# Row-matrix building split between GpSimd and ScalarE, RS transposes moved into the first t1 pass, and output-store tracking reworked over three semaphores

A Trainium2 kernel in raw Bass, reviewed for correctness before it was run.

## The reference

~~~python
import numpy as np
import jax
import jax.numpy as jnp
def _softmax(x, axis=-1):
    return jax.nn.softmax(x, axis=axis)
def _gelu(x):
    return jax.nn.gelu(x, approximate=True)
def _silu(x):
    return jax.nn.silu(x)
def _sigmoid(x):
    return jax.nn.sigmoid(x)
def _layernorm(x, axis=-1, eps=1e-05):
    m = jnp.mean(x, axis=axis, keepdims=True)
    v = jnp.var(x, axis=axis, keepdims=True)
    return (x - m) / jnp.sqrt(v + eps)
def _scatter_add(tgt, idx, src, axis=0):
    return tgt.at[idx].add(src)
def _segment_sum(src, seg, n):
    return jax.ops.segment_sum(src, seg, n)
kernel_name = 'mk_conv_seq_d2_conv_nchw16_r2_a29974'
def setup_inputs(seed: int=0):
    np.random.seed(seed)
    _w = jnp.asarray
    def _rec_inputs():
        import jax
        import jax.numpy as jnp
        _gk = jax.random.key(seed)
        x = -7.109e-05 + 0.9999 * jax.random.normal(jax.random.fold_in(_gk, 1), (1, 16, 1024, 1024), jnp.float32)
        return x
    x = _rec_inputs()
    def _L0_conv_setup():
        import jax, jax.numpy as jnp
        import numpy as np
        B, H, T, S = (1, 16, 1024, 1024)
        G, I = (1, 2)
        M = H // G
        key = jax.random.key(seed)
        ks = jax.random.split(key, 8)
        scale = 0.02
        return {'inputs': jax.random.normal(ks[0], (B, H, T, S), dtype=jnp.float32), 'w': jax.random.normal(ks[1], (G, M, M), dtype=jnp.float32) * scale, 'qw1': jax.random.normal(ks[2], (B, T, G, I, M), dtype=jnp.float32) * scale, 'qw2': jax.random.normal(ks[3], (B, T, G, I, M), dtype=jnp.float32) * scale, 'kw1': jax.random.normal(ks[4], (B, S, G, I, M), dtype=jnp.float32) * scale, 'kw2': jax.random.normal(ks[5], (B, S, G, I, M), dtype=jnp.float32) * scale, 'qdd': jax.random.normal(ks[6], (B, T, G, M), dtype=jnp.float32) * scale, 'kdd': jax.random.normal(ks[7], (B, S, G, M), dtype=jnp.float32) * scale}
    _L0_conv_all = _L0_conv_setup()
    _L0_conv_in = {k: v for k, v in _L0_conv_all.items() if k in ('w', 'qw1', 'qw2', 'kw1', 'kw2', 'qdd', 'kdd')}
    del _L0_conv_all
    def _L1_conv_setup():
        import jax, jax.numpy as jnp
        import numpy as np
        B, H, T, S = (1, 16, 1024, 1024)
        G, I = (1, 2)
        M = H // G
        key = jax.random.key(seed)
        ks = jax.random.split(key, 8)
        scale = 0.02
        return {'inputs': jax.random.normal(ks[0], (B, H, T, S), dtype=jnp.float32), 'w': jax.random.normal(ks[1], (G, M, M), dtype=jnp.float32) * scale, 'qw1': jax.random.normal(ks[2], (B, T, G, I, M), dtype=jnp.float32) * scale, 'qw2': jax.random.normal(ks[3], (B, T, G, I, M), dtype=jnp.float32) * scale, 'kw1': jax.random.normal(ks[4], (B, S, G, I, M), dtype=jnp.float32) * scale, 'kw2': jax.random.normal(ks[5], (B, S, G, I, M), dtype=jnp.float32) * scale, 'qdd': jax.random.normal(ks[6], (B, T, G, M), dtype=jnp.float32) * scale, 'kdd': jax.random.normal(ks[7], (B, S, G, M), dtype=jnp.float32) * scale}
    _L1_conv_all = _L1_conv_setup()
    _L1_conv_in = {k: v for k, v in _L1_conv_all.items() if k in ('w', 'qw1', 'qw2', 'kw1', 'kw2', 'qdd', 'kdd')}
    del _L1_conv_all
    return {'x': x, 'L0_conv_w': _L0_conv_in['w'], 'L0_conv_qw1': _L0_conv_in['qw1'], 'L0_conv_qw2': _L0_conv_in['qw2'], 'L0_conv_kw1': _L0_conv_in['kw1'], 'L0_conv_kw2': _L0_conv_in['kw2'], 'L0_conv_qdd': _L0_conv_in['qdd'], 'L0_conv_kdd': _L0_conv_in['kdd'], 'L1_conv_w': _L1_conv_in['w'], 'L1_conv_qw1': _L1_conv_in['qw1'], 'L1_conv_qw2': _L1_conv_in['qw2'], 'L1_conv_kw1': _L1_conv_in['kw1'], 'L1_conv_kw2': _L1_conv_in['kw2'], 'L1_conv_qdd': _L1_conv_in['qdd'], 'L1_conv_kdd': _L1_conv_in['kdd']}
def reference(x, L0_conv_w, L0_conv_qw1, L0_conv_qw2, L0_conv_kw1, L0_conv_kw2, L0_conv_qdd, L0_conv_kdd, L1_conv_w, L1_conv_qw1, L1_conv_qw2, L1_conv_kw1, L1_conv_kw2, L1_conv_qdd, L1_conv_kdd):
    import jax
    import jax.numpy as jnp
    def _L0_conv_ref(inputs, w, qw1, qw2, kw1, kw2, qdd, kdd):
        import jax, jax.numpy as jnp
        import numpy as np
        B, H, T, S = (1, 16, 1024, 1024)
        G, I = (1, 2)
        M = H // G
        b, h, t, s = inputs.shape
        x = inputs.reshape(b, G, h // G, t, s)
        wI = w + jnp.eye(w.shape[-1], dtype=w.dtype)
        ret = jnp.einsum('BGMTS,GMN->BGNTS', x, wI)
        hq = jnp.einsum('BGMTS,BTGIM->BGITS', x, qw1)
        ret = ret + jnp.einsum('BGITS,BTGIM->BGMTS', hq, qw2)
        hk = jnp.einsum('BGMTS,BSGIM->BGITS', x, kw1)
        ret = ret + jnp.einsum('BGITS,BSGIM->BGMTS', hk, kw2)
        ret = ret + x * qdd.transpose(0, 2, 3, 1)[:, :, :, :, None]
        ret = ret + x * kdd.transpose(0, 2, 3, 1)[:, :, :, None, :]
        return ret.reshape(b, h, t, s)
    def _L1_conv_ref(inputs, w, qw1, qw2, kw1, kw2, qdd, kdd):
        import jax, jax.numpy as jnp
        import numpy as np
        B, H, T, S = (1, 16, 1024, 1024)
        G, I = (1, 2)
        M = H // G
        b, h, t, s = inputs.shape
        x = inputs.reshape(b, G, h // G, t, s)
        wI = w + jnp.eye(w.shape[-1], dtype=w.dtype)
        ret = jnp.einsum('BGMTS,GMN->BGNTS', x, wI)
        hq = jnp.einsum('BGMTS,BTGIM->BGITS', x, qw1)
        ret = ret + jnp.einsum('BGITS,BTGIM->BGMTS', hq, qw2)
        hk = jnp.einsum('BGMTS,BSGIM->BGITS', x, kw1)
        ret = ret + jnp.einsum('BGITS,BSGIM->BGMTS', hk, kw2)
        ret = ret + x * qdd.transpose(0, 2, 3, 1)[:, :, :, :, None]
        ret = ret + x * kdd.transpose(0, 2, 3, 1)[:, :, :, None, :]
        return ret.reshape(b, h, t, s)
    def _gn(v, G=8, eps=1e-05):
        B_, C_, H_, W_ = v.shape
        g = v.reshape(B_, G, C_ // G, H_, W_)
        m = jnp.mean(g, axis=(2, 3, 4), keepdims=True)
        s = jnp.var(g, axis=(2, 3, 4), keepdims=True)
        return ((g - m) / jnp.sqrt(s + eps)).reshape(v.shape)
    def _ln_c(v, eps=1e-06):
        m = jnp.mean(v, axis=1, keepdims=True)
        s = jnp.var(v, axis=1, keepdims=True)
        return (v - m) / jnp.sqrt(s + eps)
    def _ln_t(v, eps=1e-05):
        m = jnp.mean(v, axis=-1, keepdims=True)
        s = jnp.var(v, axis=-1, keepdims=True)
        return (v - m) / jnp.sqrt(s + eps)
    def _to_tokens(v):
        B_, C_, H_, W_ = v.shape
        return v.reshape(B_, C_, H_ * W_).transpose(0, 2, 1)
    def _from_tokens(t, like):
        B_, C_, H_, W_ = like.shape
        return t.transpose(0, 2, 1).reshape(B_, C_, H_, W_)
    x = _L0_conv_ref(x, L0_conv_w, L0_conv_qw1, L0_conv_qw2, L0_conv_kw1, L0_conv_kw2, L0_conv_qdd, L0_conv_kdd)
    x = _L1_conv_ref(x, L1_conv_w, L1_conv_qw1, L1_conv_qw2, L1_conv_kw1, L1_conv_kw2, L1_conv_qdd, L1_conv_kdd)
    return x
_drawn_inputs = setup_inputs
def setup_inputs(seed=0):
    import zlib
    import numpy as np
    out = dict(_drawn_inputs(seed))
    spreads = {}
    factors = {'L0_conv_qw1': 8.0,
     'L0_conv_qw2': 8.0,
     'L0_conv_kw1': 8.0,
     'L0_conv_kw2': 8.0,
     'L0_conv_qdd': 2.851,
     'L0_conv_kdd': 2.847,
     'L1_conv_qw1': 8.0,
     'L1_conv_qw2': 8.0,
     'L1_conv_kw1': 8.0,
     'L1_conv_kw2': 8.0,
     'L1_conv_qdd': 2.851,
     'L1_conv_kdd': 2.847}
    for name, (base, spread) in spreads.items():
        noise = np.random.default_rng([zlib.crc32(name.encode()), seed]).standard_normal(out[name].shape)
        drawn = base * np.exp(spread * noise) if base else spread * noise
        out[name] = jnp.asarray(drawn.astype(out[name].dtype))
    for name, factor in factors.items():
        out[name] = (out[name] * factor).astype(out[name].dtype)
    return out
~~~

## The kernel before

This version passed the check below.

~~~python
import concourse.bass as bass
from concourse import mybir
from contextlib import ExitStack
P = 128
CH = 16
SPLIT = P // CH
T, S = 1024, 1024
COLS = S // SPLIT
ROWS = 128
BLOCKS = T // ROWS
RANK = 2
LAYERS = 2
GRP = 4
GROUPS = ROWS // GRP
RING = 4
B_SLOTS = 2
AHEAD = B_SLOTS - 1
LAG = 2
CHUNK = RING * GRP
CHUNKS = ROWS // CHUNK
SLOTS = 4
PARAMS = 2 * RANK * CH + CH
BEFORE_R = GROUPS - 2 * RING - LAG
EARLY = AHEAD + 1
DMA = 16
AT_TURNS = (1, 3)
TBANKS = CH // GRP
def cross_conv_kernel(nc, x, row_params, col_params, w, out):
    f32 = mybir.dt.float32
    ALU = mybir.AluOpType
    ACT = mybir.ActivationFunctionType
    ctx = ExitStack()
    with ctx:
        def sb(name, shape):
            return ctx.enter_context(nc.sbuf_tensor(name, shape, f32))
        def sem(name):
            return ctx.enter_context(nc.semaphore(name))
        X = sb("X", [P, ROWS + CHUNK, COLS])
        Y = sb("Y", [P, ROWS + CHUNK, COLS])
        OUT = sb("OUT", [P, SLOTS, CHUNK, COLS])
        RT = [sb(f"RT{l}", [P, ROWS, CH]) for l in range(LAYERS)]
        RS = [sb(f"RS{l}", [P, COLS, CH]) for l in range(LAYERS)]
        WA = sb("WA", [P, RING, GRP, SPLIT, CH])
        WB = sb("WB", [P, B_SLOTS, GRP, SPLIT, CH])
        ident = sb("ident", [P, P])
        mask = sb("mask", [P, SPLIT])
        QP = sb("QP", [P, LAYERS, PARAMS])
        scratch = OUT[:, :, :, :].rearrange("p a b c -> p (a b c)")
        area = SPLIT * CH * CH
        behind = X[:, ROWS:ROWS + CHUNK, :].rearrange("p a b -> p (a b)")
        def part(start, size, of=scratch):
            return of[:, start:start + size]
        AT = [part(l * area, area).rearrange("t (p c n) -> t p c n", p=SPLIT, c=CH) for l in range(LAYERS)]
        AS = [part((1 + l) * area, area).rearrange("s (p c n) -> s p c n", p=SPLIT, c=CH) for l in range(LAYERS)]
        ASTMP = part((1 + LAYERS) * area, area).rearrange("s (p c n) -> s p c n", p=SPLIT, c=CH)
        PROD = part(LAYERS * area, RANK * CH * CH).rearrange("t (i c n) -> t i c n", i=RANK, c=CH)
        KP = [part(l * SPLIT * PARAMS, SPLIT * PARAMS, behind).rearrange("s (p v) -> s p v", p=SPLIT)
              for l in range(LAYERS)]
        WI = [part(LAYERS * SPLIT * PARAMS + l * CH * CH, CH * CH, behind)
              .rearrange("s (c n) -> s c n", c=CH) for l in range(LAYERS)]
        PA = [ctx.enter_context(nc.psum_tensor(f"PA{i}", [P, GRP, P], f32)) for i in range(RING)]
        PB = [ctx.enter_context(nc.psum_tensor(f"PB{i}", [P, GRP, P], f32)) for i in range(RING)]
        x_loaded = [sem(f"x_loaded{j}") for j in range(CHUNKS)]
        q_loaded = sem("q_loaded")
        k_loaded = sem("k_loaded")
        consts_ready = sem("consts_ready")
        pool_step = sem("pool_step")
        dve_step = sem("dve_step")
        at_step = sem("at_step")
        at_ready = sem("at_ready")
        as_ready = sem("as_ready")
        r_full = sem("r_full")
        r_done = sem("r_done")
        wa_ready = sem("wa_ready")
        wb_ready = sem("wb_ready")
        a_full = sem("a_full")
        a_done = sem("a_done")
        b_full = sem("b_full")
        b_done = sem("b_done")
        stored = [sem(f"stored{b}") for b in range(2)]
        def before_t1(k):
            return 2 * GROUPS * k
        def before_s2(k):
            return 2 * GROUPS * k + GROUPS
        def before_s1(k):
            return 2 * GROUPS * k
        def before_t2(k):
            return 2 * GROUPS * k + GROUPS
        def before_r(k):
            return TBANKS + LAYERS * TBANKS + LAYERS * TBANKS * k
        def place(k):
            return CHUNK * (k % 2), ROWS * (k % 2)
        def chunk_at(k, j):
            return CHUNK * j if j else place(k)[1]
        def t2_chunk_at(o):
            return (o + 1) % CHUNKS
        def stores_of(k, o, half):
            starts = ((0, 4), (2, 6, 7))[half]
            return DMA * SPLIT * (len(starts) * k + sum(start < o - o % 2 for start in starts))
        def t2_before_t1(g):
            return min(GROUPS, 2 * (g + 1) if g < RING else g + RING + 3)
        def first(k):
            return isinstance(k, int) and k == 0
        def columns(buf, k, s):
            return buf[:, bass.ds(place(k)[0], ROWS), bass.ds(s, GRP)].rearrange("p t s -> p s t")
        def rows(buf, t):
            return buf[:, bass.ds(t, GRP), :]
        def spread(engine, dst, compact, at, ready):
            r = compact[:, bass.ds(at, GRP), :].unsqueeze(2).broadcast_to([P, GRP, SPLIT, CH])
            m = mask[:, :].unsqueeze(1).unsqueeze(3).broadcast_to([P, GRP, SPLIT, CH])
            engine.tensor_tensor(dst, r, m, ALU.mult).then_inc(ready, 1)
        block = ctx.enter_context(nc.Block())
        @block.sync
        def _(sp):
            def load_rows(l, k):
                w1, w2, dd = row_params[l]
                for src, at, size in ((w1, 0, RANK * CH), (w2, RANK * CH, RANK * CH), (dd, 2 * RANK * CH, CH)):
                    sp.dma_start(QP[:, l, at:at + size], src[bass.ds(k * ROWS, ROWS), :]).then_inc(q_loaded, DMA)
            def load_x(k, j):
                for p in range(SPLIT):
                    sp.dma_start(X[CH * p:CH * (p + 1), bass.ds(chunk_at(k, j), CHUNK), :],
                                 x[:, bass.ds(k * ROWS + CHUNK * j, CHUNK), COLS * p:COLS * (p + 1)]
                                 ).then_inc(x_loaded[j], DMA)
            def store(k, o, chunks):
                slot = o % SLOTS
                for p in range(SPLIT):
                    sp.dma_start(out[:, bass.ds(k * ROWS + CHUNK * t2_chunk_at(o), CHUNK * chunks),
                                     COLS * p:COLS * (p + 1)],
                                 OUT[CH * p:CH * (p + 1), slot:slot + chunks, :, :].rearrange(
                                     "c h t s -> c (h t) s")).then_inc(stored[slot // 2], DMA)
            def block_steps(k, loads, load_ahead):
                for o in range(CHUNKS):
                    sp.wait_ge(b_done, before_t2(k) + RING * (o + 1))
                    if loads and o + 1 < CHUNKS:
                        load_x(k + 1, o + 1)
                    if o >= CHUNKS - 2:
                        store(k, o, 1)
                    elif o % 2:
                        store(k, o - 1, 2)
                if loads:
                    sp.wait_ge(at_ready, 1 + LAYERS * (k + 1))
                    load_rows(1, k + 1)
                    load_rows(0, (k + 2) % BLOCKS)
                if load_ahead:
                    load_x(k + 2, 0)
            load_rows(0, 0)
            for j in range(CHUNKS):
                load_x(0, j)
            sp.wait_ge(at_ready, 1)
            load_rows(1, 0)
            load_rows(0, 1)
            sp.wait_ge(as_ready, LAYERS)
            sp.wait_ge(a_full, RING)
            load_x(1, 0)
            with sp.Fori(0, BLOCKS - 2) as k:
                block_steps(k, True, True)
            block_steps(BLOCKS - 2, True, False)
            block_steps(BLOCKS - 1, False, False)
            for half in range(2):
                sp.wait_ge(stored[half], stores_of(BLOCKS, 0, half))
        @block.gpsimd
        def _(pool):
            nc.gpsimd.memset(ident[:, :], 0.0).then_inc(pool_step, 1)
            nc.gpsimd.memset(mask[:, :], 1.0).then_inc(pool_step, 1)
            pool.wait_ge(pool_step, 2)
            nc.gpsimd.affine_select(out=ident[:, :], in_=ident[:, :], compare_op=ALU.not_equal, fill=1.0,
                                    base=0, pattern=[[-1, P]], channel_multiplier=1).then_inc(consts_ready, 1)
            nc.gpsimd.affine_select(out=mask[:, :], in_=mask[:, :], compare_op=ALU.is_ge, fill=0.0,
                                    base=0, pattern=[[-CH, SPLIT]], channel_multiplier=1).then_inc(pool_step, 1)
            pool.wait_ge(pool_step, 3)
            nc.gpsimd.affine_select(out=mask[:, :], in_=mask[:, :], compare_op=ALU.is_ge, fill=0.0,
                                    base=CH - 1, pattern=[[CH, SPLIT]], channel_multiplier=-1
                                    ).then_inc(consts_ready, 1)
            pool.wait_ge(consts_ready, 2)
            def row_matrices(l, before):
                shape = [P, CH, CH]
                q1, q2 = ([QP[:, l, (RANK * j + i) * CH:(RANK * j + i + 1) * CH] for i in range(RANK)]
                          for j in range(2))
                for i in range(RANK):
                    nc.gpsimd.tensor_tensor(PROD[:, i], q1[i].unsqueeze(2).broadcast_to(shape),
                                            q2[i].unsqueeze(1).broadcast_to(shape), ALU.mult).then_inc(at_step, 1)
                pool.wait_ge(at_step, before + RANK)
                diagonal = PROD[:, 0].rearrange("t c n -> t (c n)")[:, 0:CH * CH:CH + 1]
                nc.gpsimd.tensor_tensor(diagonal, diagonal, QP[:, l, 2 * RANK * CH:PARAMS], ALU.add
                                        ).then_inc(at_step, 1)
                pool.wait_ge(at_step, before + RANK + 1)
                wide = [P, SPLIT, CH * CH]
                flat = [PROD[:, i].rearrange("t c n -> t (c n)").unsqueeze(1).broadcast_to(wide) for i in range(RANK)]
                nc.gpsimd.tensor_tensor(AT[l].rearrange("t p c n -> t p (c n)"), flat[0], flat[1], ALU.add
                                        ).then_inc(at_ready, 1)
            def row_matrices_of(k, l):
                steps = RANK + 1
                n = (1, 0).index(l)
                pool.wait_ge(q_loaded, DMA * 3 * (1 + LAYERS) + DMA * 3 * LAYERS * k)
                if first(k):
                    pool.wait_ge(r_full, before_r(0))
                else:
                    for half in range(2):
                        pool.wait_ge(stored[half], stores_of(k, 0, half))
                pool.wait_ge(at_ready, 1 + n + LAYERS * k)
                row_matrices(l, steps * (1 + n) + steps * LAYERS * k)
            pool.wait_ge(q_loaded, DMA * 3)
            row_matrices(0, 0)
            pool.wait_ge(r_done, TBANKS)
            for i in range(RING):
                spread(nc.gpsimd, WA[:, i], RT[0], GRP * i, wa_ready)
            with pool.Fori(1, GROUPS // RING) as it:
                for i in range(RING):
                    pool.wait_ge(a_full, RING * it + i - RING + 1)
                    spread(nc.gpsimd, WA[:, i], RT[0], GRP * (RING * it + i), wa_ready)
            def phase(compact, before, start, end, copied):
                with pool.Fori(start, end) as it:
                    pool.wait_ge(r_done, copied)
                    for i in range(RING):
                        pool.wait_ge(a_full, before + RING * it + i - RING + 1)
                        spread(nc.gpsimd, WA[:, i], compact, GRP * (RING * it + i), wa_ready)
            def s2_weights(k):
                phase(RS[1], before_s2(k), 0, AT_TURNS[0], before_r(k))
                row_matrices_of(k, 1)
                phase(RS[1], before_s2(k), *AT_TURNS, before_r(k))
                row_matrices_of(k, 0)
                phase(RS[1], before_s2(k), AT_TURNS[1], GROUPS // RING, before_r(k))
            def t1_weights(k):
                phase(RT[0], before_t1(k), 0, GROUPS // RING, before_r(k))
            s2_weights(0)
            t1_weights(1)
            with pool.Fori(1, BLOCKS - 1) as k:
                s2_weights(k)
                t1_weights(k + 1)
            s2_weights(BLOCKS - 1)
            for g in range(RING):
                pool.wait_ge(a_full, before_t1(BLOCKS) + g - RING + 1)
                spread(nc.gpsimd, WA[:, g], RT[1], CHUNK * t2_chunk_at(0) + GRP * g, wa_ready)
            for o in range(1, CHUNKS):
                for i in range(RING):
                    pool.wait_ge(b_full, before_t2(BLOCKS - 1) + RING * (o - 1) + i + 1)
                    spread(nc.gpsimd, WA[:, i], RT[1], CHUNK * t2_chunk_at(o) + GRP * i, wa_ready)
        @block.scalar
        def _(act):
            for l in range(LAYERS):
                w1, w2, dd = col_params[l]
                for src, at, size in ((w1, 0, RANK * CH), (w2, RANK * CH, RANK * CH), (dd, 2 * RANK * CH, CH)):
                    act.dma_start(KP[l][:, :, at:at + size], src.rearrange("(p s) v -> s p v", p=SPLIT)
                                  ).then_inc(k_loaded, DMA)
                act.dma_start(WI[l], w[l].unsqueeze(0).broadcast_to([P, CH, CH])).then_inc(k_loaded, DMA)
            def copy_compact(dst, before):
                for i in range(TBANKS):
                    act.wait_ge(r_full, before + i + 1)
                    nc.scalar.activation(dst[:, :, :].rearrange("p t n -> p n t")[:, GRP * i:GRP * (i + 1), :],
                                         PA[i][:, :, :], ACT.Copy).then_inc(r_done, 1)
            def t1_copies(k):
                for i in range(RING):
                    act.wait_ge(a_full, before_t1(k) + i + 1)
                    nc.scalar.activation(rows(Y, chunk_at(k, 0) + GRP * i), PA[i][:, :, :], ACT.Copy
                                         ).then_inc(a_done, 1)
                with act.Fori(1, CHUNKS) as j:
                    for i in range(RING):
                        act.wait_ge(a_full, before_t1(k) + RING * j + i + 1)
                        nc.scalar.activation(rows(Y, CHUNK * j + GRP * i), PA[i][:, :, :], ACT.Copy
                                             ).then_inc(a_done, 1)
            copy_compact(RT[0], 0)
            t1_copies(0)
            for l in range(LAYERS):
                copy_compact(RS[l], TBANKS * (1 + l))
            def s_phase(k):
                def copy(i, g):
                    act.wait_ge(a_full, before_s2(k) + g + 1)
                    nc.scalar.activation(columns(X, k, GRP * g), PA[i][:, :, :], ACT.Copy).then_inc(a_done, 1)
                turns = BEFORE_R // RING
                with act.Fori(0, turns) as it:
                    for i in range(RING):
                        copy(i, RING * it + i)
                for g in range(RING * turns, BEFORE_R):
                    copy(g % RING, g)
                act.wait_ge(wa_ready, before_s2(k))
                if not first(k):
                    act.wait_ge(wb_ready, before_s1(k))
                copy_compact(RT[1], before_r(k))
                copy_compact(RT[0], before_r(k) + TBANKS)
                for g in range(BEFORE_R, GROUPS):
                    copy(g % RING, g)
            def block_steps(k):
                s_phase(k)
                t1_copies(k + 1)
            block_steps(0)
            with act.Fori(1, BLOCKS - 1) as k:
                block_steps(k)
            s_phase(BLOCKS - 1)
        @block.vector
        def _(dve):
            step = [0]
            def chained(instruction):
                step[0] += 1
                instruction.then_inc(dve_step, 1)
                dve.wait_ge(dve_step, step[0])
            def column_matrices(l):
                shape = [P, SPLIT, CH, CH]
                kw = [[KP[l][:, :, (RANK * j + i) * CH:(RANK * j + i + 1) * CH] for i in range(RANK)]
                      for j in range(2)]
                dd = KP[l][:, :, 2 * RANK * CH:PARAMS]
                for i in range(RANK):
                    chained(nc.vector.tensor_tensor((AS[l], ASTMP)[i], kw[0][i].unsqueeze(3).broadcast_to(shape),
                                                    kw[1][i].unsqueeze(2).broadcast_to(shape), ALU.mult))
                chained(nc.vector.tensor_tensor(AS[l], AS[l], ASTMP, ALU.add))
                diagonal = AS[l].rearrange("s p c n -> s p (c n)")[:, :, 0:CH * CH:CH + 1]
                chained(nc.vector.tensor_tensor(diagonal, diagonal, dd, ALU.add))
                wi = WI[l].rearrange("s c n -> s (c n)")
                chained(nc.vector.tensor_scalar(wi[:, 0:CH * CH:CH + 1], wi[:, 0:CH * CH:CH + 1], 1.0, None,
                                                ALU.add))
                nc.vector.tensor_tensor(AS[l], AS[l], WI[l].unsqueeze(1).broadcast_to(shape), ALU.add
                                        ).then_inc(as_ready, 1)
            def add_columns(i, k, g):
                dve.wait_ge(b_full, before_s1(k) + g + 1)
                at = columns(Y, k, GRP * g)
                nc.vector.tensor_tensor(at, PB[i][:, :, :], at, ALU.add).then_inc(b_done, 1)
            def add_rows(i, k, o):
                dve.wait_ge(b_full, before_t2(k) + RING * o + i + 1)
                nc.vector.tensor_tensor(OUT[:, o % SLOTS, GRP * i:GRP * (i + 1), :], PB[i][:, :, :],
                                        rows(X, chunk_at(k, t2_chunk_at(o)) + GRP * i), ALU.add).then_inc(b_done, 1)
            def t2_weights(slot, g):
                row = CHUNK * t2_chunk_at(g // RING) + GRP * (g % RING)
                spread(nc.vector, WB[:, slot], RT[1], row, wb_ready)
            def s_phase(k, last):
                with dve.Fori(0, GROUPS // RING - 1) as it:
                    dve.wait_ge(a_done, before_s2(k))
                    for i in range(RING):
                        spread(nc.vector, WB[:, (i + AHEAD) % B_SLOTS], RS[0], GRP * (RING * it + i + AHEAD), wb_ready)
                        add_columns(i, k, RING * it + i)
                for i in range(RING):
                    g = GROUPS - RING + i + AHEAD
                    if g < GROUPS:
                        spread(nc.vector, WB[:, (i + AHEAD) % B_SLOTS], RS[0], GRP * g, wb_ready)
                    elif not last:
                        if g == GROUPS:
                            dve.wait_ge(r_done, before_r(k) + TBANKS)
                        t2_weights((i + AHEAD) % B_SLOTS, g - GROUPS)
                    add_columns(i, k, GROUPS - RING + i)
            def t_phase(k, last):
                for o in range(CHUNKS):
                    for i in range(RING):
                        g = RING * o + i + AHEAD
                        if not last:
                            if g < GROUPS:
                                t2_weights((i + AHEAD) % B_SLOTS, g)
                            else:
                                spread(nc.vector, WB[:, (i + AHEAD) % B_SLOTS], RS[0], GRP * (g - GROUPS), wb_ready)
                        if o == i == 0:
                            dve.wait_ge(a_done, before_t1(k + 1))
                            dve.wait_ge(r_full, before_r(k + 1))
                        if i == 0 and (o >= SLOTS or not first(k)):
                            half = o % SLOTS // 2
                            dve.wait_ge(stored[half], stores_of(k, o, half))
                        add_rows(i, k, o)
            dve.wait_ge(k_loaded, DMA * 4 * LAYERS)
            for l in range(LAYERS):
                dve.wait_ge(at_ready, 1)
                column_matrices(l)
                dve.wait_ge(as_ready, l + 1)
            dve.wait_ge(consts_ready, 2)
            dve.wait_ge(r_done, 2 * TBANKS)
            for i in range(AHEAD):
                spread(nc.vector, WB[:, i], RS[0], GRP * i, wb_ready)
            s_phase(0, False)
            t_phase(0, False)
            with dve.Fori(1, BLOCKS - 1) as k:
                s_phase(k, False)
                t_phase(k, False)
            s_phase(BLOCKS - 1, True)
            t_phase(BLOCKS - 1, True)
        @block.tensor
        def _(pe):
            def transpose_bank(src, i):
                by_n = src.rearrange("t p c n -> t (p c) n")
                for j in range(GRP):
                    last = nc.tensor.transpose(PA[i][:, j, :], by_n[:, :, GRP * i + j], ident[:, :])
                last.then_inc(r_full, 1)
            def transpose_compact(src, copied=None):
                for i in range(TBANKS):
                    if copied is not None:
                        pe.wait_ge(r_done, copied + i + 1)
                    transpose_bank(src, i)
            def multiply(bank, weights, moving, full):
                for j in range(GRP):
                    last = nc.tensor.matmul(bank[:, j, :], weights[:, j].rearrange("p q n -> p (q n)"), moving(j),
                                            start=True, stop=True)
                last.then_inc(full, 1)
            def row(buf, t):
                return buf[:, bass.ds(t, 1), :].rearrange("p t s -> p (t s)")
            def column(buf, k, s):
                return buf[:, bass.ds(place(k)[0], ROWS), bass.ds(s, 1)].rearrange("p t s -> p (t s)")
            def t1(i, k, j):
                if i == 0:
                    pe.wait_ge(x_loaded[j], DMA * SPLIT * (k + 1))
                g = RING * j + i
                pe.wait_ge(wa_ready, before_t1(k) + g + 1)
                if g >= RING or not first(k):
                    pe.wait_ge(a_done, before_t1(k) + g - RING + 1)
                multiply(PA[i], WA[:, i], lambda r: row(X, chunk_at(k, j) + GRP * i + r), a_full)
            def s2(i, k, g):
                pe.wait_ge(wa_ready, before_s2(k) + g + 1)
                pe.wait_ge(a_done, before_s2(k) + g - RING + 1)
                pe.wait_ge(b_done, before_s1(k) + g + 1)
                multiply(PA[i], WA[:, i], lambda r: column(Y, k, GRP * g + r), a_full)
            def s1(i, k, g):
                pe.wait_ge(wb_ready, before_s1(k) + g + 1)
                if not (first(k) and isinstance(g, int) and g < RING):
                    pe.wait_ge(b_done, before_s1(k) + g - RING + 1)
                multiply(PB[i], WB[:, i % B_SLOTS], lambda r: column(X, k, GRP * g + r), b_full)
            def t2(k, g, last):
                i, o = g % RING, g // RING
                if last:
                    pe.wait_ge(wa_ready, before_t1(k + 1) + g + 1)
                else:
                    pe.wait_ge(wb_ready, before_t2(k) + g + 1)
                pe.wait_ge(b_done, before_t2(k) + max(0, g - RING + 1))
                multiply(PB[i], WA[:, i] if last else WB[:, i % B_SLOTS],
                         lambda r: row(Y, chunk_at(k, t2_chunk_at(o)) + GRP * i + r), b_full)
            def s_phase(k, last):
                for g in range(RING):
                    s1(g, k, g)
                    if g >= LAG:
                        s2(g - LAG, k, g - LAG)
                with pe.Fori(1, GROUPS // RING - 2) as it:
                    for i in range(RING):
                        s1(i, k, RING * it + i)
                        s2((i - LAG) % RING, k, RING * it + i - LAG)
                for i in range(LAYERS * TBANKS):
                    s1(i % RING, k, GROUPS - 2 * RING + i)
                    l = (1, 0)[i // TBANKS]
                    if i == 0:
                        pe.wait_ge(a_done, before_s2(k) + BEFORE_R)
                    if i % TBANKS == 0:
                        pe.wait_ge(at_ready, 2 + i // TBANKS + LAYERS * k)
                    if i >= RING:
                        pe.wait_ge(r_done, before_r(k) + i - RING + 1)
                    transpose_bank(AT[l], i % TBANKS)
                for g in range(BEFORE_R, GROUPS):
                    if g % RING >= BEFORE_R % RING and g < BEFORE_R + RING:
                        pe.wait_ge(r_done, before_r(k) + LAYERS * TBANKS - RING + g % RING + 1)
                    s2(g % RING, k, g)
                    if not last and g >= GROUPS - EARLY:
                        t2(k, g - GROUPS + EARLY, last)
            pe.wait_ge(consts_ready, 1)
            pe.wait_ge(at_ready, 1)
            transpose_compact(AT[0])
            pe.wait_ge(r_done, TBANKS)
            for j in range(CHUNKS):
                for i in range(RING):
                    t1(i, 0, j)
            pe.wait_ge(a_done, GROUPS)
            for l in range(LAYERS):
                pe.wait_ge(as_ready, l + 1)
                transpose_compact(AS[l], TBANKS * l if l else None)
            pe.wait_ge(r_done, before_r(0))
            def block_steps(k):
                s_phase(k, False)
                done = EARLY
                for g in range(GROUPS):
                    while done < t2_before_t1(g):
                        t2(k, done, False)
                        done += 1
                    t1(g % RING, k + 1, g // RING)
            block_steps(0)
            with pe.Fori(1, BLOCKS - 1) as k:
                block_steps(k)
            s_phase(BLOCKS - 1, True)
            for g in range(GROUPS):
                t2(BLOCKS - 1, g, True)
_LAYER_INPUTS = ['w', 'qw1', 'qw2', 'qdd', 'kw1', 'kw2', 'kdd']
def kernel(**inputs):
    import numpy as _np
    import concourse.bacc as _bacc
    from concourse import mybir as _mybir
    from concourse.bass_utils import run_bass_kernel_spmd as _run
    nc = _bacc.Bacc("TRN2", target_bir_lowering=False, num_devices=1, dynamic_dma_scratch_size=1024)
    arrays, aps = {}, {}
    for name in ['x'] + [f"L{l}_conv_{n}" for l in range(2) for n in _LAYER_INPUTS]:
        a = _np.ascontiguousarray(inputs[name])
        a = a.reshape(a.shape[1:]) if name == 'x' or name.endswith('_w') else a.reshape(a.shape[1], -1)
        arrays[f"in_{name}_dram"] = a
        aps[name] = nc.dram_tensor(f"in_{name}_dram", a.shape, _mybir.dt.from_np(a.dtype),
                                   kind="ExternalInput").ap()
    out = nc.dram_tensor("out_0_dram", (1,) + tuple(arrays["in_x_dram"].shape), _mybir.dt.float32,
                         kind="ExternalOutput").ap()
    cross_conv_kernel(
        nc, aps['x'],
        [tuple(aps[f"L{l}_conv_{n}"] for n in ('qw1', 'qw2', 'qdd')) for l in range(2)],
        [tuple(aps[f"L{l}_conv_{n}"] for n in ('kw1', 'kw2', 'kdd')) for l in range(2)],
        [aps[f"L{l}_conv_w"] for l in range(2)],
        out[0])
    r = _run(nc, [arrays], core_ids=[0])
    return r.results[0]["out_0_dram"]
~~~

## The change

The change takes work off GpSimd. GpSimd now builds only the compact 16×16 row matrix in `PROD[l]`, and ScalarE replicates it eight times into `AT[l]` with `copy_at`. The transposes of `AS` and their copies into `RS` are interleaved with the first block's t1 chunks instead of following them. Stores are re-timed and tracked by three semaphores, with `stores_of` yielding, for the slots a caller names, the semaphores and counts to wait for, so each engine waits only for the slots it is about to overwrite.

~~~diff
--- before.py
+++ after.py
@@ -22,9 +22,11 @@
 PARAMS = 2 * RANK * CH + CH
 BEFORE_R = GROUPS - 2 * RING - LAG
 EARLY = AHEAD + 1
 DMA = 16
-AT_TURNS = (1, 3)
+PROD_TURN = 3
+AT_TURN = 4
+RS_CHUNKS = (4, 6)
 TBANKS = CH // GRP
 def cross_conv_kernel(nc, x, row_params, col_params, w, out):
     f32 = mybir.dt.float32
     ALU = mybir.AluOpType
@@ -52,9 +54,10 @@
             return of[:, start:start + size]
         AT = [part(l * area, area).rearrange("t (p c n) -> t p c n", p=SPLIT, c=CH) for l in range(LAYERS)]
         AS = [part((1 + l) * area, area).rearrange("s (p c n) -> s p c n", p=SPLIT, c=CH) for l in range(LAYERS)]
         ASTMP = part((1 + LAYERS) * area, area).rearrange("s (p c n) -> s p c n", p=SPLIT, c=CH)
-        PROD = part(LAYERS * area, RANK * CH * CH).rearrange("t (i c n) -> t i c n", i=RANK, c=CH)
+        PROD = [part(LAYERS * area + l * RANK * CH * CH, RANK * CH * CH)
+                .rearrange("t (i c n) -> t i c n", i=RANK, c=CH) for l in range(LAYERS)]
         KP = [part(l * SPLIT * PARAMS, SPLIT * PARAMS, behind).rearrange("s (p v) -> s p v", p=SPLIT)
               for l in range(LAYERS)]
         WI = [part(LAYERS * SPLIT * PARAMS + l * CH * CH, CH * CH, behind)
               .rearrange("s (c n) -> s c n", c=CH) for l in range(LAYERS)]
@@ -66,8 +69,9 @@
         consts_ready = sem("consts_ready")
         pool_step = sem("pool_step")
         dve_step = sem("dve_step")
         at_step = sem("at_step")
+        prod_ready = sem("prod_ready")
         at_ready = sem("at_ready")
         as_ready = sem("as_ready")
         r_full = sem("r_full")
         r_done = sem("r_done")
@@ -76,9 +80,9 @@
         a_full = sem("a_full")
         a_done = sem("a_done")
         b_full = sem("b_full")
         b_done = sem("b_done")
-        stored = [sem(f"stored{b}") for b in range(2)]
+        stored = [sem(f"stored{n}") for n in range(3)]
         def before_t1(k):
             return 2 * GROUPS * k
         def before_s2(k):
             return 2 * GROUPS * k + GROUPS
@@ -93,11 +97,13 @@
         def chunk_at(k, j):
             return CHUNK * j if j else place(k)[1]
         def t2_chunk_at(o):
             return (o + 1) % CHUNKS
-        def stores_of(k, o, half):
-            starts = ((0, 4), (2, 6, 7))[half]
-            return DMA * SPLIT * (len(starts) * k + sum(start < o - o % 2 for start in starts))
+        def stores_of(k, o, slots):
+            for n, (starts, of) in enumerate((((0, 4), (0, 1)), ((2, 6), (2, 3)), ((7,), (3,)))):
+                done = DMA * SPLIT * (len(starts) * k + sum(start < o for start in starts))
+                if set(of) & set(slots) and not (isinstance(done, int) and done == 0):
+                    yield stored[n], done
         def t2_before_t1(g):
             return min(GROUPS, 2 * (g + 1) if g < RING else g + RING + 3)
         def first(k):
             return isinstance(k, int) and k == 0
@@ -126,28 +132,30 @@
                 for p in range(SPLIT):
                     sp.dma_start(out[:, bass.ds(k * ROWS + CHUNK * t2_chunk_at(o), CHUNK * chunks),
                                      COLS * p:COLS * (p + 1)],
                                  OUT[CH * p:CH * (p + 1), slot:slot + chunks, :, :].rearrange(
-                                     "c h t s -> c (h t) s")).then_inc(stored[slot // 2], DMA)
+                                     "c h t s -> c (h t) s")).then_inc(stored[2 if o == 7 else slot // 2], DMA)
             def block_steps(k, loads, load_ahead):
                 for o in range(CHUNKS):
                     sp.wait_ge(b_done, before_t2(k) + RING * (o + 1))
                     if loads and o + 1 < CHUNKS:
                         load_x(k + 1, o + 1)
-                    if o >= CHUNKS - 2:
+                    if o in (1, 3):
+                        store(k, o - 1, 2)
+                    elif o == 6:
+                        store(k, 4, 2)
+                    if o >= 6:
                         store(k, o, 1)
-                    elif o % 2:
-                        store(k, o - 1, 2)
                 if loads:
-                    sp.wait_ge(at_ready, 1 + LAYERS * (k + 1))
+                    sp.wait_ge(prod_ready, 1 + LAYERS * (k + 1))
                     load_rows(1, k + 1)
                     load_rows(0, (k + 2) % BLOCKS)
                 if load_ahead:
                     load_x(k + 2, 0)
             load_rows(0, 0)
             for j in range(CHUNKS):
                 load_x(0, j)
-            sp.wait_ge(at_ready, 1)
+            sp.wait_ge(prod_ready, 1)
             load_rows(1, 0)
             load_rows(0, 1)
             sp.wait_ge(as_ready, LAYERS)
             sp.wait_ge(a_full, RING)
@@ -155,10 +163,10 @@
             with sp.Fori(0, BLOCKS - 2) as k:
                 block_steps(k, True, True)
             block_steps(BLOCKS - 2, True, False)
             block_steps(BLOCKS - 1, False, False)
-            for half in range(2):
-                sp.wait_ge(stored[half], stores_of(BLOCKS, 0, half))
+            for semaphore, done in stores_of(BLOCKS, 0, range(SLOTS)):
+                sp.wait_ge(semaphore, done)
         @block.gpsimd
         def _(pool):
             nc.gpsimd.memset(ident[:, :], 0.0).then_inc(pool_step, 1)
             nc.gpsimd.memset(mask[:, :], 1.0).then_inc(pool_step, 1)
@@ -175,31 +183,28 @@
             def row_matrices(l, before):
                 shape = [P, CH, CH]
                 q1, q2 = ([QP[:, l, (RANK * j + i) * CH:(RANK * j + i + 1) * CH] for i in range(RANK)]
                           for j in range(2))
+                prod = PROD[l]
                 for i in range(RANK):
-                    nc.gpsimd.tensor_tensor(PROD[:, i], q1[i].unsqueeze(2).broadcast_to(shape),
+                    nc.gpsimd.tensor_tensor(prod[:, i], q1[i].unsqueeze(2).broadcast_to(shape),
                                             q2[i].unsqueeze(1).broadcast_to(shape), ALU.mult).then_inc(at_step, 1)
                 pool.wait_ge(at_step, before + RANK)
-                diagonal = PROD[:, 0].rearrange("t c n -> t (c n)")[:, 0:CH * CH:CH + 1]
+                nc.gpsimd.tensor_tensor(prod[:, 0], prod[:, 0], prod[:, 1], ALU.add).then_inc(at_step, 1)
+                pool.wait_ge(at_step, before + RANK + 1)
+                diagonal = prod[:, 0].rearrange("t c n -> t (c n)")[:, 0:CH * CH:CH + 1]
                 nc.gpsimd.tensor_tensor(diagonal, diagonal, QP[:, l, 2 * RANK * CH:PARAMS], ALU.add
-                                        ).then_inc(at_step, 1)
-                pool.wait_ge(at_step, before + RANK + 1)
-                wide = [P, SPLIT, CH * CH]
-                flat = [PROD[:, i].rearrange("t c n -> t (c n)").unsqueeze(1).broadcast_to(wide) for i in range(RANK)]
-                nc.gpsimd.tensor_tensor(AT[l].rearrange("t p c n -> t p (c n)"), flat[0], flat[1], ALU.add
-                                        ).then_inc(at_ready, 1)
-            def row_matrices_of(k, l):
+                                        ).then_inc(prod_ready, 1)
+            def row_matrices_of(k):
                 steps = RANK + 1
-                n = (1, 0).index(l)
                 pool.wait_ge(q_loaded, DMA * 3 * (1 + LAYERS) + DMA * 3 * LAYERS * k)
+                pool.wait_ge(at_ready, 1 + LAYERS * k)
                 if first(k):
                     pool.wait_ge(r_full, before_r(0))
-                else:
-                    for half in range(2):
-                        pool.wait_ge(stored[half], stores_of(k, 0, half))
-                pool.wait_ge(at_ready, 1 + n + LAYERS * k)
-                row_matrices(l, steps * (1 + n) + steps * LAYERS * k)
+                for semaphore, done in stores_of(k, 0, [2]):
+                    pool.wait_ge(semaphore, done)
+                for n, l in enumerate((1, 0)):
+                    row_matrices(l, steps * (1 + n) + steps * LAYERS * k)
             pool.wait_ge(q_loaded, DMA * 3)
             row_matrices(0, 0)
             pool.wait_ge(r_done, TBANKS)
             for i in range(RING):
@@ -214,13 +219,11 @@
                     for i in range(RING):
                         pool.wait_ge(a_full, before + RING * it + i - RING + 1)
                         spread(nc.gpsimd, WA[:, i], compact, GRP * (RING * it + i), wa_ready)
             def s2_weights(k):
-                phase(RS[1], before_s2(k), 0, AT_TURNS[0], before_r(k))
-                row_matrices_of(k, 1)
-                phase(RS[1], before_s2(k), *AT_TURNS, before_r(k))
-                row_matrices_of(k, 0)
-                phase(RS[1], before_s2(k), AT_TURNS[1], GROUPS // RING, before_r(k))
+                phase(RS[1], before_s2(k), 0, PROD_TURN, before_r(k))
+                row_matrices_of(k)
+                phase(RS[1], before_s2(k), PROD_TURN, GROUPS // RING, before_r(k))
             def t1_weights(k):
                 phase(RT[0], before_t1(k), 0, GROUPS // RING, before_r(k))
             s2_weights(0)
             t1_weights(1)
@@ -248,29 +251,49 @@
                     act.wait_ge(r_full, before + i + 1)
                     nc.scalar.activation(dst[:, :, :].rearrange("p t n -> p n t")[:, GRP * i:GRP * (i + 1), :],
                                          PA[i][:, :, :], ACT.Copy).then_inc(r_done, 1)
             def t1_copies(k):
+                def copy(i, j):
+                    act.wait_ge(a_full, before_t1(k) + RING * j + i + 1)
+                    at = chunk_at(k, 0) if isinstance(j, int) and j == 0 else CHUNK * j
+                    nc.scalar.activation(rows(Y, at + GRP * i), PA[i][:, :, :], ACT.Copy).then_inc(a_done, 1)
                 for i in range(RING):
-                    act.wait_ge(a_full, before_t1(k) + i + 1)
-                    nc.scalar.activation(rows(Y, chunk_at(k, 0) + GRP * i), PA[i][:, :, :], ACT.Copy
-                                         ).then_inc(a_done, 1)
-                with act.Fori(1, CHUNKS) as j:
-                    for i in range(RING):
-                        act.wait_ge(a_full, before_t1(k) + RING * j + i + 1)
-                        nc.scalar.activation(rows(Y, CHUNK * j + GRP * i), PA[i][:, :, :], ACT.Copy
-                                             ).then_inc(a_done, 1)
+                    copy(i, 0)
+                if first(k):
+                    for j in range(1, CHUNKS):
+                        if j in RS_CHUNKS:
+                            copy_compact(RS[RS_CHUNKS.index(j)], TBANKS * (1 + RS_CHUNKS.index(j)))
+                        for i in range(RING):
+                            copy(i, j)
+                else:
+                    with act.Fori(1, CHUNKS) as j:
+                        for i in range(RING):
+                            copy(i, j)
+            def copy_at(l, n):
+                act.wait_ge(prod_ready, n)
+                wide = [P, SPLIT, CH * CH]
+                nc.scalar.activation(AT[l].rearrange("t p c n -> t p (c n)"),
+                                     PROD[l][:, 0].rearrange("t c n -> t (c n)").unsqueeze(1).broadcast_to(wide),
+                                     ACT.Copy).then_inc(at_ready, 1)
+            copy_at(0, 1)
             copy_compact(RT[0], 0)
             t1_copies(0)
-            for l in range(LAYERS):
-                copy_compact(RS[l], TBANKS * (1 + l))
             def s_phase(k):
                 def copy(i, g):
                     act.wait_ge(a_full, before_s2(k) + g + 1)
                     nc.scalar.activation(columns(X, k, GRP * g), PA[i][:, :, :], ACT.Copy).then_inc(a_done, 1)
                 turns = BEFORE_R // RING
-                with act.Fori(0, turns) as it:
+                with act.Fori(0, AT_TURN) as it:
                     for i in range(RING):
                         copy(i, RING * it + i)
+                if first(k):
+                    act.wait_ge(r_full, before_r(0))
+                for semaphore, done in stores_of(k, 0, [0, 1]):
+                    act.wait_ge(semaphore, done)
+                copy_at(1, 2 + LAYERS * k)
+                copy_at(0, 3 + LAYERS * k)
+                for g in range(RING * AT_TURN, RING * turns):
+                    copy(g % RING, g)
                 for g in range(RING * turns, BEFORE_R):
                     copy(g % RING, g)
                 act.wait_ge(wa_ready, before_s2(k))
                 if not first(k):
@@ -346,11 +369,11 @@
                                 spread(nc.vector, WB[:, (i + AHEAD) % B_SLOTS], RS[0], GRP * (g - GROUPS), wb_ready)
                         if o == i == 0:
                             dve.wait_ge(a_done, before_t1(k + 1))
                             dve.wait_ge(r_full, before_r(k + 1))
-                        if i == 0 and (o >= SLOTS or not first(k)):
-                            half = o % SLOTS // 2
-                            dve.wait_ge(stored[half], stores_of(k, o, half))
+                        if i == 0:
+                            for semaphore, done in stores_of(k, o, [o % SLOTS]):
+                                dve.wait_ge(semaphore, done)
                         add_rows(i, k, o)
             dve.wait_ge(k_loaded, DMA * 4 * LAYERS)
             for l in range(LAYERS):
                 dve.wait_ge(at_ready, 1)
@@ -373,12 +396,10 @@
                 by_n = src.rearrange("t p c n -> t (p c) n")
                 for j in range(GRP):
                     last = nc.tensor.transpose(PA[i][:, j, :], by_n[:, :, GRP * i + j], ident[:, :])
                 last.then_inc(r_full, 1)
-            def transpose_compact(src, copied=None):
+            def transpose_compact(src):
                 for i in range(TBANKS):
-                    if copied is not None:
-                        pe.wait_ge(r_done, copied + i + 1)
                     transpose_bank(src, i)
             def multiply(bank, weights, moving, full):
                 for j in range(GRP):
                     last = nc.tensor.matmul(bank[:, j, :], weights[:, j].rearrange("p q n -> p (q n)"), moving(j),
@@ -444,15 +465,16 @@
             pe.wait_ge(at_ready, 1)
             transpose_compact(AT[0])
             pe.wait_ge(r_done, TBANKS)
             for j in range(CHUNKS):
+                if j in RS_CHUNKS:
+                    l = RS_CHUNKS.index(j)
+                    pe.wait_ge(a_done, before_t1(0) + RING * j)
+                    pe.wait_ge(as_ready, l + 1)
+                    transpose_compact(AS[l])
+                    pe.wait_ge(r_done, TBANKS * (2 + l))
                 for i in range(RING):
                     t1(i, 0, j)
-            pe.wait_ge(a_done, GROUPS)
-            for l in range(LAYERS):
-                pe.wait_ge(as_ready, l + 1)
-                transpose_compact(AS[l], TBANKS * l if l else None)
-            pe.wait_ge(r_done, before_r(0))
             def block_steps(k):
                 s_phase(k, False)
                 done = EARLY
                 for g in range(GROUPS):
~~~

## The check

The check is the build for the chip, then a run in the instruction-level simulator with its race detector on. The run must end, and the outputs must be finite and agree with the reference within bounds. The ways it can end:

A. it passes
B. a data race: two accesses to the same memory (SBUF, PSUM or DRAM) that nothing orders, a PSUM bank conflict among them
C. a semaphore race: a wait that different increments can meet, or an increment or clear that is not ordered with a wait and can change what the wait sees
D. deadlock or hang: instructions wait on each other for ever, whether the build finds the cycle, the simulator stops, or the run times out
E. NaN or inf turns up in an output or on the way
F. wrong values: finite, but they differ from the reference by more than the check allows
G. a read of memory that was never written or still holds another tile's data, or an access out of bounds
H. the build refuses the kernel: no space, an operand or instruction that the hardware rules do not allow, or a check of the builder such as low-precision accumulation
I. the chip stops the program with an error

## The review, before the run

**Store tracking (`stored`, `stores_of`), the least trusted place.** `stored[0]` counts the stores starting at o=0 and 4 (slots 0, 1). `stored[1]` counts those at 2 and 6, and `stored[2]` the one at 7. Each store is 8 DMAs of 16, so 128.

The old count was `sum(start < o - o % 2 ...)`. The new one is `sum(start < o for start in starts)`. VectorE calls it per chunk, before `add_rows`: `for semaphore, done in stores_of(k, o, [o % SLOTS])`.

Block 0, worked out:
- o=0, slots [0]: no start lies below 0, so done = 0 and nothing is yielded. `add_rows` runs four times and `b_done` goes from 32 to 36.
- o=1, slots [1]: group `(0, 4)` covers slot 1, and start 0 < 1. So done = 128·(2·0+1) = 128, and VectorE waits for `stored[0] >= 128` before its first `add_rows` of o=1.
- The only store that can supply that 128 is `store(0, 0, 2)`. SyncE issues it under `if o in (1, 3)`, after `sp.wait_ge(b_done, before_t2(k) + RING * (o + 1))`, that is `b_done >= 40`.
- `b_done` 37..40 come from the four `add_rows` of o=1, which sit behind VectorE's wait.

VectorE therefore waits for a store of the pair it is still filling, and SyncE waits for that pair to be filled. Nothing else increments `stored[0]`, and no other engine adds to `b_done`. The cycle closes in the first block. o=3 and o=5 have the same form: at o=5, start 4 < 5, while chunks 4 and 5 are stored only at o=6. The dropped `- o % 2` was what kept the current pair out of the count.

**PROD and AT.**
- `PROD[0]` and `PROD[1]` lie in the first 1024 elements of slot 2, over `AS[1]`. The first write of `AS[1]` waits for `at_ready` 1, which comes after ScalarE's read of `PROD[0]`. Safe.
- In block 0, GpSimd waits for `r_full >= 12`, so the transposes of `AS[1]` are finished. It also waits for `at_ready >= 1 + 2k`, so the previous copies have read `PROD`. Safe.
- `AT[1]` overlays `AS[0]` in slot 1. ScalarE waits for `r_full >= 12`, and in later blocks for `stored[0] >= 256k`. Safe.
- VectorE's first `add_rows` waits for `r_full >= before_r(k + 1)`, which follows TensorE's read of both `AT`. Safe.

**Counts.**
- `at_step` rises 3 per matrix, which matches `before` = 0, 3+6k and 6+6k.
- `prod_ready` and `at_ready` are 1, then 2+2k for layer 1 and 3+2k for layer 0. ScalarE's and TensorE's waits match.
- `q_loaded` is 144+96k, as before. Row parameters are reloaded only after `prod_ready`, which the last reader of `QP` increments. Safe.

**RS transposes inside t1.** TensorE waits for `a_done >= 16` (then 24) and for `as_ready`, transposes into the four PA banks, and waits for `r_done` 8 (then 12). ScalarE makes the matching `copy_compact` calls before the copies of chunks 4 and 6, with `before` 4 and 8. PA banks are free at each switch, and no cycle arises there.

**Removed `a_done >= GROUPS` wait.** `s2` reads Y only after `b_done >= g+1`, and VectorE's first `add_columns` follows `a_done >= 32`. Safe.

**`behind` area.** `load_x(1, 0)` still waits for `as_ready` 2. Safe.

**ScalarE order.** `copy_at` comes after 16 copies, and GpSimd builds `PROD` after 12 weight groups. GpSimd does not depend on those later copies, so this makes no cycle.

**Build and numerics.** The in-place add and the stride-0 broadcast copy have ordinary shapes. Rank sum, then diagonal, then replication gives the same sum apart from rounding. Nothing before the stall looks racy.

Chances: A 2%, B 2%, C 1%, D 92%, E 0.5%, F 1%, G 0.5%, H 1%, I 0%.

Forecast: D

## The result

The version deadlocked.

~~~text
DeadlockException: Deadlock detected!
simulate(): machine quiescent with 6 timeline(s) still parked — deadlock:
  core 0 I-1935: parked on SemWait { wait: SyncWait { sync_type: semaphore, id: 121, ant_name: Some("a_full"), wait_mode: sem_ge_imm, wait_value: Some(68), wait_reg: None }, receive_overhead_ns: 8 }
  core 0 I-1937: parked on DeviceAcquire { device: Engine { engine: Activation, component: WAIT_STAGE }, role: OTHER, parts: DeviceParts { mask: 65535, mode: 0 } }
  core 0 I-2672: parked on SemWait { wait: SyncWait { sync_type: semaphore, id: 125, ant_name: Some("stored0"), wait_mode: sem_ge_imm, wait_value: Some(128), wait_reg: None }, receive_overhead_ns: 11 }
  core 0 I-4102: parked on SemWait { wait: SyncWait { sync_type: semaphore, id: 120, ant_name: Some("wb_ready"), wait_mode: sem_ge_imm, wait_value: Some(39), wait_reg: None }, receive_overhead_ns: 12 }
  core 0 I-6940: parked on SemWait { wait: SyncWait { sync_type: semaphore, id: 124, ant_name: Some("b_done"), wait_mode: sem_ge_reg, wait_value: None, wait_reg: Some("SP_tmp_192") }, receive_overhead_ns: 0 }
  core 0 I-7060: parked on SemWait { wait: SyncWait { sync_type: semaphore, id: 121, ant_name: Some("a_full"), wait_mode: sem_ge_reg, wait_value: None, wait_reg: Some("Pool_tmp_1238") }, receive_overhead_ns: 8 }
  Core 0: DVE waits for SP, SP waits for DVE.
  The program has branches, so an instruction said to be still to come may never run.
  Core 0: DVE is stuck at I-2672 (EventSemaphore, just before kernel.py:341): stored0 (Sem125) is 0 and must be >= 128. SP I-245 (DMACopy, kernel.py:133) would add 16, but comes 17 instructions after I-6940, where SP is stuck; 47 more instructions would add to it.
  Core 0: SP is stuck at I-6940 (FusedRegOps, just before kernel.py:127): b_done (Sem124) is 36 and must be >= 40. DVE I-2673 (TensorTensor, kernel.py:341) would add 1, but comes 1 instruction after I-2672, where DVE is stuck; 107 more instructions would add to it.
  Core 0: PE is stuck at I-4102 (EventSemaphore, just before kernel.py:405): wb_ready (Sem120) is 38 and must be >= 39. DVE I-2674 (TensorTensor, kernel.py:117) would add 1, but comes 2 instructions after I-2672, where DVE is stuck; 73 more instructions would add to it.
  Core 0: PL is stuck at I-7060 (FusedRegOps, just before kernel.py:117): a_full (Sem121) is 67 and must be >= 68. PE I-4118 (Matmult, kernel.py:405) would add 1, but comes 14 instructions after I-4102, where PE is stuck; 92 more instructions would add to it.
[cut]
~~~

## The repair

A later version passed the same check. Against the failing version:

~~~diff
--- before.py
+++ after.py
@@ -100,7 +100,7 @@
             return (o + 1) % CHUNKS
         def stores_of(k, o, slots):
             for n, (starts, of) in enumerate((((0, 4), (0, 1)), ((2, 6), (2, 3)), ((7,), (3,)))):
-                done = DMA * SPLIT * (len(starts) * k + sum(start < o for start in starts))
+                done = DMA * SPLIT * (len(starts) * k + sum(start < o - o % 2 for start in starts))
                 if set(of) & set(slots) and not (isinstance(done, int) and done == 0):
                     yield stored[n], done
         def t2_before_t1(g):
~~~

## Why

The fault is one expression in `stores_of`:

`done = DMA * SPLIT * (len(starts) * k + sum(start < o for start in starts))`

VectorE asks it, before the first `add_rows` of each chunk, how many stores must have finished before slot `o % SLOTS` may be overwritten. Chunks 0 to 5 go out in pairs, chunks 6 and 7 singly. The first pair, at slots 0 and 1, is one store starting at 0, issued only after both chunks are filled. For `o` = 1, 3 and 5, `start < o` counts the pair that is still being filled.

**Code order on VectorE, block 0.** At o=0, `stores_of(0, 0, [0])` gives 0, so nothing is yielded. Four `add_rows` run. At o=1, first trip of `i`, the order is:
- `t2_weights`;
- the wait from `stores_of(0, 1, [1])`, where start 0 < 1, so `stored0 >= 128`;
- the first `add_rows` of the chunk.

**Code order on SyncE, k=0, o=1.** The order is:
- `sp.wait_ge(b_done, before_t2(k) + RING * (o + 1))`, that is 32 + 8 = 40;
- `load_x(k + 1, 2)`;
- `store(k, 0, 2)`, the first instruction stream that adds to `stored0`.

So VectorE's wait stands before the `add_rows` that would raise `b_done` from 36 to 40. SyncE's wait stands before the store that would raise `stored0` from 0. Each waits for what lies behind the other's wait. The tool prints exactly this: "stored0 (Sem125) is 0 and must be >= 128" and "b_done (Sem124) is 36 and must be >= 40".

**The other parked engines follow from it.**
- `wb_ready` stands at 1 (initial) + 32 (`s_phase`) + 4 (o=0) + 1 (o=1, before the wait) = 38. TensorE's `t2` with g=6 needs 32 + 7 = 39.
- In `block_steps`, `t2_before_t1(3)` is 8, so that `t2` precedes `t1` group 3. `a_full` therefore stops at 64 + 3 = 67.
- ScalarE wants 68 for the copy i=3 of chunk 0. GpSimd wants 68 for `RING * it + i` = 7, since 64 + 7 − 3 = 68.

**The repair** is the one line, with `start < o - o % 2`. Chunks 1, 3, 5 and 7 now count only stores that start before their own pair. At o=1 of block 0 this gives 0 and no wait.

It is a cure, not a silencing. The waits that protect a slot remain: o=5 still needs `stored[0] >= 128` (the store of chunks 0 and 1), o=7 still needs `stored[1] >= 128` (chunks 2 and 3), and later blocks keep the `len(starts) * k` term. The callers with `o` = 0 and all even chunks get the same numbers as before the repair.

By arithmetic, the failing formula also closes a cycle at o=3 (`stored[1] >= 128`, issued at o=3) and at o=5 (`stored[0] >= 256`, the second store issued at o=6). Neither was reached. At o=7 it asks for the store of chunk 6 as well, which is issued after o=6, so that wait is only longer than needed.

The third `stored` semaphore, the later `store(k, 4, 2)`, the split of `PROD` and `AT`, and the `RS_CHUNKS` transposes have nothing to do with the failure. The passing version keeps them all. Whether they save time is not shown.

## On a chip

A chip would hang too: both waits are real semaphore waits, and in the code every instruction that raises `stored0` stands behind SyncE's wait, and every one that could supply the missing `b_done` counts stands behind VectorE's. The Trainium skill's page "Debugging Trainium Hangs" lists an unsatisfiable set of semaphore waits as a cause of kernel hangs, which end in an execution timeout. No chip run is shown.

## The review in hindsight

The review was right, in letter and in cause. The deciding step was evaluating the new expression at a real odd chunk: "group `(0, 4)` covers slot 1, and start 0 < 1. So done = 128·(2·0+1) = 128". It then asked which instruction could supply that 128, and found `store(0, 0, 2)` behind `b_done >= 40`, with counts 37..40 behind VectorE's own wait.

The tool's values (`stored0` 0 of 128, `b_done` 36 of 40) are the ones the review worked out. It also named the dropped `- o % 2`, which is the whole repair. The later version passes with the `PROD`, `AT` and `RS` parts unchanged, which agrees with the areas the review called safe. No real flaw stands out.

## What to carry to other kernels

When a helper that computes a wait threshold is rewritten, evaluate it for every residue of its index, not only the even or first case, and name the instruction that supplies the last increment. If buffers are drained in pairs, a wait before filling the second half must not count the coming drain of the pair being filled, but must still count the earlier drain that frees its slot. Then check that the supplier is not itself behind a count that the waiter has yet to give. A large change can fail through one rounding term, so compare old and new formulas term by term.
